# A change to a kernel

A Trainium2 kernel in raw Bass. Each change is traced through the code before it is run; then its result is given, and at the end why.

## The inputs

From the reference program:

~~~python
kernel_name = 'mk_conv_seq_d4_conv_nhwc768_r2_ee526c'
~~~

The reference program's inputs, by name, type and shape:

~~~text
x: float32 [2, 64, 64, 384]
L0_conv_w1: float32 [2, 8, 48, 48]
L0_conv_b1: float32 [2, 8, 48]
L0_conv_w2: float32 [2, 8, 48, 48]
L0_conv_b2: float32 [2, 8, 48]
L1_conv_ln1_g: float32 [384]
L1_conv_ln1_b: float32 [384]
L1_conv_ln2_g: float32 [384]
L1_conv_ln2_b: float32 [384]
L1_conv_w1: float32 [2, 8, 48, 48]
L1_conv_b1: float32 [2, 8, 48]
L1_conv_w2: float32 [2, 8, 48, 48]
L1_conv_b2: float32 [2, 8, 48]
L1_conv_mlp_w1: float32 [384, 1536]
L1_conv_mlp_b1: float32 [1536]
L1_conv_mlp_w2: float32 [1536, 384]
L1_conv_mlp_b2: float32 [384]
L2_conv_w1r: float32 [48, 48]
L2_conv_w1i: float32 [48, 48]
L2_conv_b1: float32 [48, 2]
L2_conv_w2r: float32 [48, 48]
L2_conv_w2i: float32 [48, 48]
L2_conv_b2: float32 [48, 2]
L3_conv_w1: float32 [8, 48, 48, 2]
L3_conv_b1: float32 [8, 48, 2]
L3_conv_w2: float32 [8, 48, 48, 2]
L3_conv_b2: float32 [8, 48, 2]
~~~

## The kernel

This version passes the check below. Parts that the changes do not touch are left out, as marked.

~~~python
from contextlib import ExitStack
import concourse.bass as bass
from concourse import mybir
ALU = mybir.AluOpType
ACT = mybir.ActivationFunctionType
F32 = mybir.dt.float32
F32R = mybir.dt.float32r
P = 128
BATCH, SIDE, CHANNELS = 2, 64, 384
BLOCKS, BLOCK = 8, 48
PAIR = 2 * BLOCK
PAIRS = CHANNELS // PAIR
HALF = SIDE // 2
HIDDEN = 4 * CHANNELS
KC, HC = CHANNELS // P, HIDDEN // P
# ... lines 16 to 18 left out
WPART = 2 * CHANNELS
WPARTS = KC * HIDDEN // WPART
# ... lines 21 to 24 left out
LAYERS = 4
SPAN = BATCH * HALF
CHAN = 8
# ... lines 28 to 45 stand in the diff
W_COLS = BIAS + 1
MINUS = ROWS
READY_SECOND = MINUS + BLOCK
READY_BIAS = READY_SECOND + PAIR
W_ALL = READY_BIAS + 1
W_STEPS = 6
class Layer:
    def __init__(self, index, kh, forward, inverse, act, shrink, norm):
        self.index, self.kh, self.forward, self.inverse = index, kh, forward, inverse
# ... lines 55 to 68 stand in the diff
        return slot, C_D2A if slot < BATCH else C_D2
LAYER = [Layer(0, SIDE, 1.0, 1.0 / SIDE, ACT.Relu, True, False),
         Layer(1, HALF, 1.0 / SIDE, 1.0, ACT.Gelu, False, True),
         Layer(2, SIDE, 1.0 / SIDE, 1.0, ACT.Relu, True, False),
         Layer(3, SIDE, 1.0 / SIDE, 1.0, ACT.Relu, True, False)]
SEGMENTS = [(0, BLOCKS), (BLOCKS, 2 * BLOCKS), (2 * BLOCKS, 4 * BLOCKS)]
UNITS = LAYERS * PAIRS
def layer_of(g):
    return LAYER[g // BLOCKS]
def groups_before(g):
    return sum(LAYER[n // BLOCKS].n for n in range(g))
GROUPS = [(g, t) for g in range(LAYERS * BLOCKS) for t in range(LAYER[g // BLOCKS].n)]
def spread_of(count):
# ... lines 82 to 109 stand in the diff
    return sum(TWINS * (2 if leads(n) else 4) for n in range(g)) + k * (2 if leads(g) else 4)
def z_shared_before(g, k=0):
    return sum(2 * TWINS for n in range(g) if leads(n)) + (2 * k if leads(g) else 0)
# ... lines 113 to 124 left out
def build(nc, x, consts, spectral, lncols, ln1, cols, w1, w2, b2, out):
    with ExitStack() as ctx:
        def sb(name, shape):
            return ctx.enter_context(nc.sbuf_tensor(name, shape, F32))
        def sbr(name, shape):
            return ctx.enter_context(nc.sbuf_tensor(name, shape, F32R))
        def sem(name):
            return ctx.enter_context(nc.semaphore(name))
        after = [nc.dram_tensor(f"after_{n}", (BATCH, SIDE * SIDE, CHANNELS), F32).ap() for n in range(4)]
        layer_in = [x, after[0], after[2], after[3]]
        layer_out = [after[0], after[1], after[3], out]
        const = sb("const", [P, C_COLS])
        lnrow = sb("lnrow", [P, 2, CHANNELS])
        colp = sb("colp", [P, HC + 2 * KC])
        stat = sb("stat", [P, 4, 6])
        mv = sb("mv", [P, SIDE, 2])
        rstd = sb("rstd", [P, SIDE])
        shift = sb("shift", [P, SIDE])
        lncol = sb("lncol", [P, 2, BLOCKS])
# ... lines 144 to 149 stand in the diff
        xs = [sb("xs0", [P, SIDE, PAIR])]
        with ExitStack() as scope:
            def sb(name, shape, dtype=F32):
                return scope.enter_context(nc.sbuf_tensor(name, shape, dtype))
            xs.extend([sb("xs1", [P, SIDE, PAIR]), sb("xs2", [P, SIDE, PAIR])])
            with nc.sbuf_tensor("wraw", [P, WPART], F32) as wraw:
                pass
# ... lines 157 to 167 stand in the diff
            def sb(name, shape, dtype=F32):
                return scope.enter_context(nc.sbuf_tensor(name, shape, dtype))
            om = sb("om", [P, 2, 4, CHANNELS])
# ... lines 171 to 185 left out
            gl = sb("gl", [P, 4, TOKENS], F32R)
            xh = sb("xh", [P, 2, 4, CHANNELS])
            mth[0] = sb("mth0", [P, KC, TOKENS], F32R)
# ... lines 189 to 197 stand in the diff
        x_loaded = [sem(f"x_loaded{n}") for n in range(3)]
        stored = [sem(f"stored{n}") for n in range(3)]
# ... lines 200 to 209 stand in the diff
        xt_ready = sem("xt_ready")
        st_done, mv_ready, rs_step, rstd_ready = sem("st_done"), sem("mv_ready"), sem("rs_step"), sem("rstd_ready")
        wpart_loaded, wpart_high = sem("wpart_loaded"), sem("wpart_high")
        w1_loaded, w1_low = sem("w1_loaded"), sem("w1_low")
        w2_loaded, w2_high, w2_low = sem("w2_loaded"), sem("w2_high"), sem("w2_low")
        m_loaded = [sem("m_loaded0"), sem("m_loaded1")]
        m_stored = [sem("m_stored0"), sem("m_stored1")]
        st2_done, mv2_ready, rs2_step, rstd2_ready = sem("st2_done"), sem("mv2_ready"), sem("rs2_step"), sem("rstd2_ready")
        xh_ready, skip_ready = sem("xh_ready"), sem("skip_ready")
        head_copied, tail_copied = sem("head_copied"), sem("tail_copied")
        turned, mt_ready, mt_high, mt_low = sem("turned"), sem("mt_ready"), sem("mt_high"), sem("mt_low")
        mm1_done, g_ready, g_high, g_low = sem("mm1_done"), sem("g_ready"), sem("g_high"), sem("g_low")
        mm2_done, om_ready = sem("mm2_done"), sem("om_ready")
        def basis(col, width=P):
            return const[:, col:col + width]
# ... lines 225 to 236 stand in the diff
            data = ps[j * SIDE:(j + 1) * SIDE, banks[0]:banks[1] + 1, :]
            return (to.rearrange("p (k b) c -> p k b c", b=BATCH),
                    data.rearrange("p b (c a k) -> p a k b c", a=2, k=HALF)[:, a])
# ... lines 240 to 244 left out
        block = ctx.enter_context(nc.Block())
        @block.sync
        def _(sp):
# ... lines 248 to 355 left out
        def _(pe):
            def f1(g, k):
                L = layer_of(g)
                chunk = CHUNKS * g + 2 * k + 1
                if L.norm and g == BLOCKS:
                    pe.wait_ge(rows_ready, SIDE)
                elif L.norm:
                    pe.wait_ge(xn_ready, chunk - CHUNKS * (BLOCKS + 1) + 1)
                else:
                    pe.wait_ge(xt_ready, chunk + 1 - (CHUNKS * BLOCKS if L.index > 1 else 0))
                free = z_before(g, k - 1 if leads(g) and k == TWINS - 1 else k)
                shared = z_shared_before(g, k - 1 if k == TWINS - 1 else 0)
                if free:
                    pe.wait_ge(z_ready, free)
                if shared:
                    pe.wait_ge(z_shared, shared)
# ... lines 372 to 377 stand in the diff
                        rows = slice(b * SIDE, (b + 1) * SIDE)
                        for j in range(2):
                            mm = pe.matmul(ps[j * SIDE:(j + 1) * SIDE, banks[b], c * SPAN:(c + 1) * SPAN],
                                           xn[rows, slot, first + j, :], const[rows, C_D1:C_D1 + SPAN],
                                           start=True, stop=True)
                mm.then_inc(f1_done, 1)
            def f2(g, t):
                L = layer_of(g)
                if t == 0:
                    pe.wait_ge(z_ready, z_before(g + 1))
                    if leads(g):
                        pe.wait_ge(z_shared, z_shared_before(g + 1))
                    if g == 0:
                        pe.wait_ge(s_second, 16)
                        pe.wait_ge(gap_clear, 1)
                start, size = L.groups[t]
                for n in range(size):
                    slot, col = L.column(start + n)
                    for a in range(2):
                        mm = pe.matmul(ps[a * SIDE:a * SIDE + BLOCK, F2_BANK, n * L.kh:(n + 1) * L.kh],
                                       z[:, g % 2, slot, :], basis(col + a * SIDE, L.kh), start=True, stop=True)
                mm.then_inc(f2_done, 1)
            def m1(g, t):
                L = layer_of(g)
# ... lines 402 to 407 left out
                for rows in (slice(0, SIDE), slice(SIDE, ROWS)):
                    mm = pe.matmul(ps[rows, M1_BANK, 0:width], w[unit % 2][0:MIX, g % 2, rows],
                                   zf[0:MIX, n % 2, 0:width], start=True, stop=True)
                mm.then_inc(m1_done, 1)
            def m2(g, t):
                L = layer_of(g)
                n = groups_before(g) + t
                pe.wait_ge(h_ready, n + 1)
                if n >= 2:
                    pe.wait_ge(u_ready, spread_of(n - 1))
                bank = M2_BANKS[n % 2]
# ... lines 419 to 424 stand in the diff
                        mm = pe.matmul(ps[b * SIDE:(b + 1) * SIDE, bank, p * PAIR:(p + 1) * PAIR],
                                       h[0:ROWS, n % 2, c * SIDE:(c + 1) * SIDE],
                                       mix[0:ROWS, g % 2, col:col + PAIR], start=True, stop=True)
                    mm.then_inc(m2_done, 1)
# ... lines 429 to 431 left out
                for q in range(size // BATCH):
                    for a in range(2):
                        col = READY_SECOND + a * BLOCK
                        mm = pe.matmul(ps[a * SIDE:(a + 1) * SIDE, bank, q * BLOCK:(q + 1) * BLOCK],
# ... lines 436 to 442 stand in the diff
                    if g == 0:
                        pe.wait_ge(s_const, 16)
# ... lines 445 to 474 stand in the diff
                for g in range(first, last):
                    L = layer_of(g)
                    for t in range(L.n):
                        if t:
# ... lines 479 to 521 stand in the diff
                if k >= 2:
                    pe.wait_ge(mt_ready, KC * r + k - 1 + i * (2 * KC))
                for j in range(4):
                    mm = pe.transpose(ps[:, TURN_BANKS[k % 2], j * P:(j + 1) * P],
                                      xh[:, r, j, k * P:(k + 1) * P], ident)
                mm.then_inc(turned, 1)
            def token_mlp():
                def first(r, i, n):
# ... lines 530 to 535 left out
                    for k in range(KC):
                        at = slice(k * HIDDEN + n * P, k * HIDDEN + (n + 1) * P)
                        for m, (a, b) in enumerate([(w1h, mth), (w1h, mtl), (w1l, mth)]):
                            mm = pe.matmul(ps[:, MM1_BANKS[n % 2], :], a[:, at], b[r][:, k, :],
                                           start=k == 0 and m == 0, stop=k == KC - 1 and m == 2)
                    mm.then_inc(mm1_done, 1)
                def second(r, i, n):
# ... lines 543 to 548 left out
                    for j in range(4):
                        part = slice(j * P, (j + 1) * P)
# ... lines 551 to 576 left out
        def _(act):
            def f1(g, k, pieces):
                act.wait_ge(f1_done, TWINS * g + k + 1)
                banks = LEAD_BANKS[k] if leads(g) else F1_BANKS
                for j, a in pieces:
                    to, data = spectrum_piece(g, k, j, a, banks)
                    act.activation(to, data, ACT.Copy, scale=layer_of(g).forward).then_inc(z_ready, 1)
# ... lines 584 to 591 left out
            def f2(g, t):
                L = layer_of(g)
                n = groups_before(g) + t
                act.wait_ge(f2_done, n + 1)
                width = L.groups[t][1] * L.kh
                to, data = zf[0:MIX, n % 2, 0:width], ps[0:MIX, F2_BANK, 0:width]
                if not L.norm:
                    act.activation(to, data, ACT.Copy).then_inc(zf_ready, 1)
                    return
                block = g - BLOCKS
                if g == BLOCKS and t == 0:
                    act.wait_ge(s_wts, 48)
                    act.wait_ge(col_ready, 1)
                done = act.activation(to, data, ACT.Identity, scale=lncol[0:MIX, 0, block:block + 1])
                if t:
                    done.then_inc(zf_ready, 1)
                else:
                    done.then_inc(zf_part, 1)
                    act.wait_ge(zf_part, block + 1)
                    step = slice(0, BATCH * L.kh, L.kh)
                    act.activation(zf[0:BLOCK, n % 2, step], ps[0:BLOCK, F2_BANK, step], ACT.Identity,
                                   scale=lncol[0:BLOCK, 0, block:block + 1],
                                   bias=lncol[0:BLOCK, 1, block:block + 1]).then_inc(zf_ready, 1)
            def m1(g, t):
                L = layer_of(g)
# ... lines 617 to 621 left out
            def m2(g, t):
                L = layer_of(g)
                act.wait_ge(m2_done, groups_before(g) + t + 1)
                bank = M2_BANKS[(groups_before(g) + t) % 2]
# ... lines 626 to 641 stand in the diff
            def spectral(first, last):
                if LAYER[first // BLOCKS].norm:
                    for r in range(SIDE):
# ... lines 645 to 647 left out
                for g in range(first, last):
                    L = layer_of(g)
                    for t in range(L.n):
                        late = at_slot(L.f1_at, t - 1) if g + 1 < last else []
# ... lines 652 to 657 stand in the diff
                            m1(g, t - 1)
# ... lines 659 to 682 stand in the diff
                            m2(g - 1, L.n - 1)
                        if g == 1 and 1 <= t <= WPARTS:
                            split(t - 1)
                g = last - 1
                m1(g, layer_of(g).n - 1)
# ... lines 688 to 694 stand in the diff
                act.wait_ge(turned, KC * r + k + 1 + i * (2 * KC))
                act.activation(mt[:, k, :], ps[:, TURN_BANKS[k % 2], :], ACT.Identity,
                               scale=colp[:, HC + k:HC + k + 1],
                               bias=colp[:, HC + KC + k:HC + KC + k + 1]).then_inc(mt_ready, 1)
            def token_mlp():
                def first(r, i, n):
# ... lines 701 to 705 left out
                    act.activation(gh[:, n % 4, :], g[:, n % 2, :], ACT.Copy).then_inc(g_high, 1)
# ... lines 707 to 711 left out
                def body(i, last):
                    tile(0, i, (1, i))
                    tile(1, i, None if last else (0, i + 1))
# ... lines 715 to 721 stand in the diff
                for n in range(HC // 2):
                    split_second(n)
# ... lines 724 to 736 left out
        def _(dve):
            def f1(g, k):
                dve.wait_ge(f1_done, TWINS * g + k + 1)
                for j, a in PIECES[2:4]:
                    to, data = spectrum_piece(g, k, j, a, LEAD_BANKS[k])
                    dve.tensor_scalar(to, data, layer_of(g).forward, None, ALU.mult).then_inc(z_shared, 1)
            def m2(g, t):
                L = layer_of(g)
                dve.wait_ge(m2_done, groups_before(g) + t + 1)
# ... lines 746 to 751 stand in the diff
                        dve.wait_ge(u_ready, spread_of(groups_before(g) + t))
                    dve.tensor_scalar(part, data, LAMBDA, -LAMBDA, ALU.min, ALU.max).then_inc(clamped, 1)
# ... lines 754 to 799 stand in the diff
                if n == CHUNKS:
                    dve.wait_ge(mv_ready, SIDE)
                    dve.wait_ge(rstd_ready, ROWCHUNKS)
                    dve.wait_ge(x_loaded[buffer_of(unit)], LOADS * (uses_before(unit) + 1))
                if k == 0 and g % 2 == 0:
                    dve.wait_ge(x_loaded[buffer_of(unit)], LOADS * (uses_before(unit) + 1))
                dve.wait_ge(sum_ready, n - RING + 1)
                to = xn[:, n % RING]
                mean = mv[:, :, 0].unsqueeze(1).to_broadcast([P, CHAN, SIDE])
                dve.tensor_tensor(to, channels(g, k), mean, ALU.subtract).then_inc(centred, 1)
                dve.wait_ge(centred, n - CHUNKS + 1)
                dve.tensor_tensor(to, to, rstd[:, :].unsqueeze(1).to_broadcast([P, CHAN, SIDE]),
                                  ALU.mult).then_inc(xn_ready, 1)
            def split_first(n):
# ... lines 814 to 818 left out
                dve.tensor_tensor(low, raw, high, ALU.subtract).then_inc(w1_low, 1)
            def spectral(first, last):
                norm = LAYER[first // BLOCKS].norm
                for k in range(TWINS):
                    f1(first, k)
                if norm:
                    for n in range(CHUNKS, CHUNKS + AHEAD):
                        centre(n)
# ... lines 827 to 861 stand in the diff
                    normalise(0, 0)
            def statistics(r, i):
                dve.wait_ge(m_loaded[r], 16 * BATCH + i * (16 * BATCH))
                for j in range(4):
                    dve.bn_stats(stat[:, j, :], xm[:, r, j, :]).then_inc(st2_done, 1)
                dve.wait_ge(st2_done, 4 * (r + 1) + i * 8)
                dve.tensor_copy(counts[:, :], stat[:, :, 0])
                for j in range(4):
                    dve.bn_aggr(mv2[:, r, j, :], stat[:, j, :]).then_inc(mv2_ready, 1)
# ... lines 871 to 927 left out
        def _(pool):
# ... lines 929 to 1009 left out
                    if g == 1:
                        weights(1)
# ... lines 1012 to 1020 stand in the diff
            spectral(*SEGMENTS[1])
            weights(2 * PAIRS + 1)
# ... lines 1023 to 1025 left out
def host_constants():
    import numpy as np
    n, f = np.arange(SIDE), 2 * np.pi / SIDE
    half = np.arange(HALF)
    col = np.stack([np.cos(f * np.outer(n, half)), -np.sin(f * np.outer(n, half))], 1)
    col[:, 1, 0] = (-1.0) ** n
# ... lines 1032 to 1039 stand in the diff
    d2a, d2b = np.block([[c, -s], [o, o]]), np.block([[o, o], [c, -s]])
    d5 = np.block([[c, s], [-s, c]])
    d5h = np.concatenate([d5[0:HALF], d5[SIDE:SIDE + HALF], np.zeros((SIDE, P))], 0)
# ... lines 1043 to 1049 left out
def pack_spectral(w1, b1, w2, b2, one):
    import numpy as np
    t = np.zeros((BLOCKS, P, W_COLS), np.float32)
    for row in range(2):
        rows = slice(row * SIDE, row * SIDE + BLOCK)
        for to in range(2):
# ... lines 1056 to 1064 left out
    for row in range(2):
# ... lines 1066 to 1103 left out
~~~

## The check

Each version is built for the chip and then run in the instruction-level simulator with its race detector on. The run must end, and the outputs must be finite and agree with the reference within bounds. A version can fail by a data race, a semaphore race, a deadlock, NaN or inf, wrong values, a read of memory that it has not written, or a refusal by the build. The simulator fills memory that was never written with NaN and refuses most reads of bytes that still belong to an earlier tile. The race detector takes semaphore waits and drains, with what follows from them, as order. Queue order serves between TensorE's matmuls and transposes, except in the row-tile case below; on another engine it does not order a compute instruction's write after an earlier compute instruction's read, whatever the distance. It also counts as data races, when nothing orders them, two engines on one PSUM bank and 32-partition quadrant, reads included; two matmuls from different row tiles of one tiling mode into one bank and quadrant; and two Pool instructions in which different Q7 cores both read or both write the same 16 partitions, the cores being counted from each operand's start partition. A wait on an engine's compute instruction covers its earlier compute instructions. Most reads of SBUF or PSUM bytes last written under another tensor's name are refused, padding included.

## Change 1, to the kernel above

~~~diff
--- before.py
+++ after.py
@@ -28,18 +28,22 @@
 CHUNKS = BLOCK // CHAN
 TWINS = CHUNKS // 2
 PIECES = ((0, 0), (0, 1), (1, 1), (1, 0))
+BURST_ROWS, BURST_PART = 32, 16
+BURSTS = SIDE // BURST_ROWS
 ROWCHUNK = 8
 ROWCHUNKS = SIDE // ROWCHUNK
 PARTS = 4
 PART_ROWS = SIDE // PARTS
 COLS = 8
 RING = CHUNKS
-AHEAD = 3
+AHEAD = 2
 STATS = PAIRS + 1
 SIGNS = 5
 C_D1 = 0
 C_D2, C_D2A, C_D2B, C_SIGN = [SPAN + P * n for n in range(4)]
-C_ID, C_D5, C_D5H, C_D6, C_COLS = [C_SIGN + SIGNS + P * n for n in range(5)]
+C_ID, C_D5, C_D5H, C_D6 = [C_SIGN + SIGNS + P * n for n in range(4)]
+C_COLS = C_D6 + 2 * SIDE
+TWO = BLOCK // 2
 ROWS = ONE_ROW + 1
 MIX = SIDE + BLOCK
 SECOND, BIAS = ROWS, ROWS + PAIR
@@ -55,14 +59,14 @@
         self.act, self.shrink, self.norm = act, shrink, norm
         self.full = kh == SIDE
         self.spread = 2 * BATCH if self.full else BATCH
-        self.first_rows = 1 if self.full else 0
+        self.first_burst = 1 if self.full else 0
         sizes = [6, 8, 8, 8, 8, 8, 8, 6, 6] if self.full else [16] * 4
         starts = [sum(sizes[:n]) for n in range(len(sizes))]
         self.groups = list(zip(starts, sizes))
         self.n = len(sizes)
-        self.f1_at = [0, 3, 6] if self.full else [0, 1, 2]
-        self.centre_at = [0, 0, 1, 2, 2, 3]
-        self.f5_at = [2, 3, 4, 5, 6, 7] if self.full else [1, 1, 2, 2, 3, 3]
+        self.f1_at = [2, 4, 6] if self.full else [1, 2, 3]
+        self.centre_at = [0, 1, 1, 2, 3, 3]
+        self.f5_at = [2, 3, 4, 5, 6, 6] if self.full else [1, 1, 2, 2, 3, 3]
     def column(self, slot):
         if slot >= SPAN:
             return slot - SPAN, C_D2B
@@ -82,28 +86,21 @@
     return sum(layer_of(g).spread for g, _ in GROUPS[:count])
 def imag_of(count):
     return sum(BATCH for g, _ in GROUPS[:count] if layer_of(g).norm)
-def drains(g, k):
-    last = [b for _, b in SEGMENTS if g < b][0]
-    return g == last - 1 or g == last - 2 and k >= layer_of(g).first_rows
-ROW_CHUNKS = [(g, k) for g in range(LAYERS * BLOCKS) for k in range(ROWCHUNKS)]
-def row_bank(g, k):
-    return 1 if drains(g, k) and k % 2 else 0
-def rows_to_clear(g, k):
-    n = ROWCHUNKS * g + k
-    earlier = [m for m in range(n) if row_bank(*ROW_CHUNKS[m]) == row_bank(g, k)]
-    return earlier[-1] + 1 if earlier else 0
+def segment_of(g):
+    return [segment for segment in SEGMENTS if segment[0] <= g][-1]
+def full_before(g):
+    return sum(layer_of(n).full for n in range(g))
 def shrunk_before(g):
     return sum(LAYER[n // BLOCKS].n for n in range(g) if LAYER[n // BLOCKS].shrink)
 def buffer_of(unit):
     return unit % 3 if unit < 2 * PAIRS else (unit - 2 * PAIRS) % 3
 def uses_before(unit):
     return sum(buffer_of(n) == buffer_of(unit) for n in range(unit))
-def rows_at(g, t):
+def bursts_at(g, t):
     if not layer_of(g).full:
-        return [(g - 2, 2 * t), (g - 2, 2 * t + 1)]
-    if t == layer_of(g).n - 1:
-        return [(g - 1, 0)]
-    return [(g - 2, t + 1)] if t < ROWCHUNKS - 1 else []
+        return [(g - 2, r) for r in range(BURSTS)] if t == 0 else []
+    return {1: [(g - 2, 1)], layer_of(g).n - 1: [(g - 1, 0)]}.get(t, [])
+STATS_AT = {0: (0, 1), 2: (2,), 3: (3,), 4: (4,), 5: (5,), 6: (6,), 7: (7,)}
 def leads(g):
     return any(g == first for first, _ in SEGMENTS)
 def z_before(g, k=0):
@@ -144,6 +141,7 @@
         mv2 = sb("mv2", [P, 2, 4, 2])
         rstd2 = sb("rstd2", [P, 2, 4])
         power = sb("power", [P, 1])
+        turned_last = sb("turned_last", [P, 2, BLOCK])
         eps = sb("eps", [P, 1])
         counts = sb("counts", [P, 4])
         w1h = sbr("w1h", [P, KC * HIDDEN])
@@ -157,11 +155,12 @@
             st = sb("st", [P, SIDE, STATS, 6])
             xn = sb("xn", [P, RING, CHAN, SIDE])
             z = sb("z", [P, 2, SPAN, BLOCK])
-            u = sb("u", [P, 2, BLOCK, SPAN + BATCH])
+            u = sb("u", [P, 2, BATCH, TWO, 2, HALF])
+            last = sb("last", [P, 2, BATCH, BLOCK])
             zf = sb("zf", [P, 2, COLS * SIDE])
             h = sb("h", [P, 2, COLS * SIDE])
             clamp = sb("clamp", [P, COLS * BLOCK])
-            v = sb("v", [P, 2, SIDE, BLOCK])
+            v = sb("v", [P, 2, BATCH, SIDE, TWO])
             wstage = sb("wstage", [P, 2, 2, W_COLS])
             w = [sb(f"w{n}", [P, 2, W_ALL]) for n in range(2)]
         with ExitStack() as scope:
@@ -189,9 +188,9 @@
             mtl[0] = sb("mtl0", [P, KC, TOKENS], F32R)
             gh = sb("gh", [P, 4, TOKENS], F32R)
         ps = ctx.enter_context(nc.psum_tensor("ps", [P, 8, 512], F32))
-        F1_BANKS, M2_BANKS, F6_BANKS = (0, 1), (4, 7), (6, 0)
-        F2_BANK, M1_BANK, F5_BANK = 2, 3, 5
-        LAST_BANKS = (F5_BANK, M1_BANK)
+        F1_BANKS, M2_BANKS, F5_BANKS = (0, 1), (4, 7), (5, 6)
+        F2_BANK, M1_BANK = 2, 3
+        BURST_BANKS, LAST_BURST_BANKS = (*F1_BANKS, *F5_BANKS), (M1_BANK, *M2_BANKS, F1_BANKS[0])
         LEAD_BANKS = (F1_BANKS, (6, 7), F1_BANKS)
         TURN_BANKS, MM1_BANKS, MM2_BANKS = (6, 7), (4, 5), (0, 1, 2, 3)
         s_first, s_second, s_const, s_wts = sem("s_first"), sem("s_second"), sem("s_const"), sem("s_wts")
@@ -200,10 +199,11 @@
         x_first = sem("x_first")
         w_loaded, w_ready = [sem("w_loaded0"), sem("w_loaded1")], sem("w_ready")
         f1_done, f2_done, m1_done, m2_done = sem("f1_done"), sem("f2_done"), sem("m1_done"), sem("m2_done")
-        f5_done, f6_done = sem("f5_done"), sem("f6_done")
+        f5_done, f6_half, f6_done = sem("f5_done"), sem("f6_half"), sem("f6_done")
         z_ready, zf_ready, h_ready = sem("z_ready"), sem("zf_ready"), sem("h_ready")
         clamped, u_ready, v_ready = sem("clamped"), sem("u_ready"), sem("v_ready")
-        res_ready, gap_clear, u_clear = sem("res_ready"), sem("gap_clear"), sem("u_clear")
+        res_ready, gap_clear = sem("res_ready"), sem("gap_clear")
+        last_ready, last_done, last_kept, v_whole = sem("last_ready"), sem("last_done"), sem("last_kept"), sem("v_whole")
         u_imag, z_shared = sem("u_imag"), sem("z_shared")
         centred, xn_ready, rows_ready, sum_ready = sem("centred"), sem("xn_ready"), sem("rows_ready"), sem("sum_ready")
         gained, zf_part, u_part, col_ready = sem("gained"), sem("zf_part"), sem("u_part"), sem("col_ready")
@@ -225,12 +225,25 @@
         ident = basis(C_ID)
         LOADS = 16 * BATCH * PARTS
         TURN_AT = 8
+        LAST_AT, LAST_SLOT, LAST_MOVES = COLS * BLOCK, 2, 16 * 2 * BATCH
         def image(a, b, first, rows, unit):
             i = unit % PAIRS
             return a[b].rearrange("(h w) c -> w h c", w=SIDE)[:, first:first + rows, i * PAIR:(i + 1) * PAIR]
-        def residual(g, first, rows):
-            n = g % 2
-            return xs[buffer_of(g // 2)][:, first:first + rows, n * BLOCK:(n + 1) * BLOCK]
+        def residual(g, first, half):
+            channel = g % 2 * BLOCK + half * TWO
+            return xs[buffer_of(g // 2)][:, first:first + BURST_PART, channel:channel + TWO]
+        def modes(g, rows, b, start, size):
+            return u[rows, g % 2, b].rearrange("p t j k -> p j t k")[:, :, :, start // BATCH:min(start + size, SPAN) // BATCH]
+        def inverse_bank(g, k):
+            if g + 1 < segment_of(g)[1]:
+                return F5_BANKS[k % 2]
+            return (M1_BANK, M2_BANKS[groups_before(g + 1) % 2])[k % 2]
+        def last_bank(g):
+            if g + 1 < segment_of(g)[1]:
+                return M2_BANKS[(groups_before(g + 1) + LAST_SLOT) % 2]
+            return M2_BANKS[(groups_before(g + 1) - 1) % 2]
+        def burst_banks(g, r):
+            return LAST_BURST_BANKS if r and g + 1 == segment_of(g)[1] else BURST_BANKS
         def spectrum_piece(g, k, j, a, banks):
             first = 2 * k * CHAN + j
             to = z[a * SIDE:(a + 1) * SIDE, g % 2, :, first:first + 2 * CHAN - 1:2]
@@ -372,6 +385,8 @@
                 banks = LEAD_BANKS[k] if leads(g) else F1_BANKS
                 if leads(g) and g and k == 1:
                     pe.wait_ge(res_ready, ROWCHUNKS * g)
+                if k == 0 and g - 3 >= segment_of(g)[0]:
+                    pe.wait_ge(res_ready, ROWCHUNKS * (g - 3) + 6)
                 for c in range(CHAN):
                     slot, first = (chunk - 1 + c // (CHAN // 2)) % RING, c % (CHAN // 2) * 2
                     for b in range(BATCH):
@@ -419,6 +434,8 @@
                 mix = w[g // 2 % 2]
                 start, size = L.groups[t]
                 if L.full:
+                    if t == LAST_SLOT and g > segment_of(g)[0]:
+                        f5_last(g - 1)
                     for c in range(size):
                         p, b = c // BATCH, c % BATCH
                         col = READY_SECOND if start + c < SPAN else MINUS
@@ -436,7 +453,16 @@
                                        h[0:ROWS, n % 2, q * SIDE:(q + 1) * SIDE],
                                        mix[0:ROWS, g % 2, col:col + BLOCK], start=True, stop=True)
                 mm.then_inc(m2_done, 1)
-            def f5(g, k, bank=F5_BANK, reuse=1):
+            def f5_last(g):
+                pe.wait_ge(last_ready, 2 * BATCH * full_before(g + 1))
+                bank = last_bank(g)
+                if g + 1 == segment_of(g)[1]:
+                    pe.wait_ge(u_ready, spread_of(groups_before(g + 1)))
+                for b in range(BATCH):
+                    mm = pe.matmul(ps[b * SIDE:(b + 1) * SIDE, bank, LAST_AT:LAST_AT + BLOCK],
+                                   basis(C_D5 + SIDE, SIDE), last[:, g % 2, b, :], start=True, stop=True)
+                mm.then_inc(last_done, 1)
+            def f5(g, k):
                 L = layer_of(g)
                 n = CHUNKS * g + k
                 if k == 0:
@@ -445,30 +471,48 @@
                     pe.wait_ge(u_ready, spread_of(groups_before(g + 1)))
                     if L.norm:
                         pe.wait_ge(u_imag, imag_of(groups_before(g + 1)))
-                    if L.norm and g % BLOCKS < 2:
-                        pe.wait_ge(u_clear, 2)
-                if n >= reuse:
-                    pe.wait_ge(v_ready, n + 1 - reuse)
+                if k < 2 and g - 1 >= segment_of(g)[0] and g + 1 < segment_of(g)[1]:
+                    pe.wait_ge(res_ready, ROWCHUNKS * (g - 1) + 7 + k)
+                if n >= 2:
+                    pe.wait_ge(v_ready, n - 1)
+                b, bank = k // TWINS, inverse_bank(g, k)
                 for c in range(CHAN):
+                    first = k % TWINS * CHAN + c
                     for a in range(2):
                         mm = pe.matmul(ps[a * SIDE:(a + 1) * SIDE, bank, c * SIDE:(c + 1) * SIDE],
-                                       u[:, g % 2, k * CHAN + c, BATCH * a:BATCH * a + SPAN],
+                                       u[:, g % 2, b, first].rearrange("p j k -> p (j k)"),
                                        basis((C_D5 if L.full else C_D5H) + a * SIDE, SIDE),
                                        start=True, stop=True)
                 mm.then_inc(f5_done, 1)
-            def f6(g, k):
-                n = ROWCHUNKS * g + k
-                if k == 0:
+            def f6(g, r):
+                first, last = segment_of(g)
+                column = C_D6 if layer_of(g).full else C_D6 + SIDE
+                if r == 0:
                     pe.wait_ge(v_ready, CHUNKS * (g + 1))
-                clear = rows_to_clear(g, k)
-                if clear:
-                    pe.wait_ge(res_ready, clear)
-                rows = slice(k * ROWCHUNK, (k + 1) * ROWCHUNK)
-                for a in range(2):
-                    mm = pe.matmul(ps[a * SIDE:(a + 1) * SIDE, F6_BANKS[row_bank(g, k)], 0:ROWCHUNK * BLOCK],
-                                   basis(C_D6 + a * SIDE, SIDE), v[:, g % 2, rows, :].rearrange("p h c -> p (h c)"),
-                                   start=True, stop=True)
-                mm.then_inc(f6_done, 1)
+                    if layer_of(g).full:
+                        pe.wait_ge(v_whole, LAST_MOVES * full_before(g + 1))
+                    if g + 1 == last:
+                        pe.wait_ge(res_ready, ROWCHUNKS * g)
+                    elif layer_of(g).full:
+                        pe.wait_ge(z_ready, z_before(min(g + 3, last)))
+                elif g + 1 == last:
+                    pe.wait_ge(res_ready, ROWCHUNKS * g + 1)
+                else:
+                    pe.wait_ge(res_ready, ROWCHUNKS * g + 4)
+                for step in range(2):
+                    if step:
+                        pe.wait_ge(f6_half, BURSTS * g + r + 1)
+                    for n, bank in enumerate(burst_banks(g, r)):
+                        part, half = n // 2, n % 2
+                        a = part ^ step
+                        quadrant = slice((2 * a + half) * HALF, (2 * a + half + 1) * HALF)
+                        rows = slice(r * BURST_ROWS + part * BURST_PART, r * BURST_ROWS + (part + 1) * BURST_PART)
+                        for b in range(BATCH):
+                            mm = pe.matmul(ps[b * SIDE:(b + 1) * SIDE, bank, 0:BURST_PART * TWO],
+                                           const[quadrant, column:column + SIDE],
+                                           v[quadrant, g % 2, b, rows, :].rearrange("p h c -> p (h c)"),
+                                           start=step == 0, stop=step == 1)
+                    mm.then_inc(f6_done if step else f6_half, 1)
             def spectral(first, last):
                 for k in range(TWINS):
                     f1(first, k)
@@ -479,43 +523,37 @@
                             m1(g, t - 1)
                         elif g > first:
                             m1(g - 1, layer_of(g - 1).n - 1)
-                        rows = [r for r in rows_at(g, t) if r[0] >= first]
+                        bursts = [r for r in bursts_at(g, t) if r[0] >= first]
                         ahead = at_slot(L.f1_at, t) if g + 1 < last else []
                         behind = at_slot(L.f5_at, t) if g > first else []
                         if not L.full:
-                            for r in rows[0:1]:
-                                f6(*r)
-                        f2(g, t)
-                        if L.full:
-                            for r in rows:
-                                f6(*r)
                             for k in ahead:
                                 f1(g + 1, k)
-                        for k in behind[0:1]:
-                            f5(g - 1, k)
-                        if not L.full:
-                            for r in rows[1:]:
-                                f6(*r)
+                        f2(g, t)
+                        for r in bursts[0:1]:
+                            f6(*r)
+                        if L.full:
                             for k in ahead:
                                 f1(g + 1, k)
-                        for k in behind[1:]:
+                        for k in behind:
                             f5(g - 1, k)
                         if t:
                             m2(g, t - 1)
                         elif g > first:
                             m2(g - 1, layer_of(g - 1).n - 1)
+                        for r in bursts[1:]:
+                            f6(*r)
                 g = last - 1
                 m1(g, layer_of(g).n - 1)
-                for k in range(L.first_rows, 4):
-                    f6(g - 1, k)
+                for r in range(L.first_burst, BURSTS):
+                    f6(g - 1, r)
                 m2(g, layer_of(g).n - 1)
-                f6(g - 1, 4)
                 for k in range(CHUNKS):
-                    if k < 3:
-                        f6(g - 1, 5 + k)
-                    f5(g, k, LAST_BANKS[k % 2], 2)
-                for k in range(ROWCHUNKS):
-                    f6(g, k)
+                    f5(g, k)
+                    if k == 1 and L.full:
+                        f5_last(g)
+                for r in range(BURSTS):
+                    f6(g, r)
             def turn(r, i, k):
                 if k == 0:
                     pe.wait_ge(xh_ready, 4 * (r + 1) + i * 8)
@@ -626,16 +664,25 @@
                 start, size = L.groups[t]
                 for b in range(BATCH):
                     part = slice(SIDE + b * HALF, SIDE + (b + 1) * HALF)
-                    act.activation(u[HALF:SIDE, g % 2, :, start + b:start + size:BATCH],
-                                   ps[part, bank, 0:size // BATCH * BLOCK].rearrange("p (s c) -> p c s", c=BLOCK),
+                    act.activation(modes(g, slice(HALF, SIDE), b, start, size),
+                                   ps[part, bank, 0:size // BATCH * BLOCK].rearrange("p (s j t) -> p j t s", j=2, t=TWO),
                                    ACT.Copy).then_inc(u_imag, 1)
-            def f5(g, k, bank=F5_BANK):
+            def f5(g, k):
                 act.wait_ge(f5_done, CHUNKS * g + k + 1)
                 if k == 0 and g >= 2:
-                    act.wait_ge(f6_done, ROWCHUNKS * (g - 1))
-                act.activation(v[:, g % 2, :, k * CHAN:(k + 1) * CHAN],
-                               ps[:, bank, :].rearrange("p (c h) -> p h c", h=SIDE), ACT.Copy,
+                    act.wait_ge(f6_done, BURSTS * (g - 1))
+                first = k % TWINS * CHAN
+                act.activation(v[:, g % 2, k // TWINS, :, first:first + CHAN],
+                               ps[:, inverse_bank(g, k), :].rearrange("p (c h) -> p h c", h=SIDE), ACT.Copy,
                                scale=layer_of(g).inverse).then_inc(v_ready, 1)
+            def place_last(g):
+                act.wait_ge(v_ready, CHUNKS * (g + 1))
+                act.wait_ge(last_kept, full_before(g + 1))
+                for b in range(BATCH):
+                    for j in range(2):
+                        row = SIDE + j * HALF
+                        act.dma_start(v[row:row + 1, g % 2, b], turned_last[b * SIDE:(b + 1) * SIDE, g % 2, j * TWO:(j + 1) * TWO]
+                                      ).then_inc(v_whole, 16)
             def split(m):
                 act.wait_ge(wpart_loaded, 16 * (m + 1))
                 act.activation(w1h[:, m * WPART:(m + 1) * WPART], wraw[:, :], ACT.Copy).then_inc(wpart_high, 1)
@@ -652,6 +699,8 @@
                         ahead = at_slot(L.f1_at, t) if g + 1 < last else []
                         behind = at_slot(L.f5_at, t) if g > first else []
                         if L.full:
+                            if t == L.f5_at[-1] + 1 and g > first:
+                                place_last(g - 1)
                             for k in late:
                                 f1(g + 1, k, PIECES[2:3])
                         if t:
@@ -659,24 +708,19 @@
                         elif g > first:
                             m1(g - 1, layer_of(g - 1).n - 1)
                         if not L.full:
-                            for k in late:
-                                f1(g + 1, k, PIECES[2:4])
+                            for k in ahead:
+                                f1(g + 1, k, PIECES[0:2])
                         f2(g, t)
                         if L.full:
                             for k in late:
                                 f1(g + 1, k, PIECES[3:4])
                             for k in ahead:
                                 f1(g + 1, k, PIECES[0:2])
-                        for k in behind[0:1]:
+                        else:
+                            for k in ahead:
+                                f1(g + 1, k, PIECES[2:4])
+                        for k in behind:
                             f5(g - 1, k)
-                        if not L.full:
-                            for k in ahead:
-                                f1(g + 1, k, PIECES[0:1])
-                        for k in behind[1:]:
-                            f5(g - 1, k)
-                        if not L.full:
-                            for k in ahead:
-                                f1(g + 1, k, PIECES[1:2])
                         if L.norm and t:
                             m2(g, t - 1)
                         elif L.norm and g > first:
@@ -688,7 +732,9 @@
                 if layer_of(g).norm:
                     m2(g, layer_of(g).n - 1)
                 for k in range(CHUNKS):
-                    f5(g, k, LAST_BANKS[k % 2])
+                    f5(g, k)
+                if layer_of(g).full:
+                    place_last(g)
             def turn(r, i, k):
                 if r == 0 and k == 0 and first_of(i):
                     act.wait_ge(s_wts, 48)
@@ -715,7 +761,7 @@
                 def split_second(n):
                     at = slice(n * CHANNELS, (n + 1) * CHANNELS)
                     act.activation(w2h[:, at], w2raw[:, at], ACT.Copy).then_inc(w2_high, 1)
-                act.wait_ge(res_ready, ROWCHUNKS * (2 * BLOCKS - 1) + 1)
+                act.wait_ge(res_ready, ROWCHUNKS * (2 * BLOCKS - 1) + 2)
                 act.activation(xm[:, 0, :, CHANNELS - PAIR:], xs[buffer_of(2 * PAIRS - 1)][:, 0:4, :],
                                ACT.Copy).then_inc(head_copied, 1)
                 act.wait_ge(w2_loaded, 16)
@@ -746,6 +792,8 @@
                 bank = M2_BANKS[(groups_before(g) + t) % 2]
                 start, size = L.groups[t]
                 if L.full:
+                    if t == LAST_SLOT and g > segment_of(g)[0]:
+                        f5_last(g - 1)
                     pairs = size // BATCH
                     part, data = clamp[:, 0:pairs * PAIR], ps[:, bank, 0:pairs * PAIR]
                     if groups_before(g) + t:
@@ -754,46 +802,57 @@
                     dve.wait_ge(clamped, shrunk_before(g) + t + 1)
                     for b, a in ((0, 0), (0, 1), (1, 1), (1, 0)):
                         mine, to = slice(b * SIDE, (b + 1) * SIDE), slice(a * SIDE, (a + 1) * SIDE)
-                        whole, limited = (d[mine].rearrange("p (s a c) -> p a c s", a=2, c=BLOCK)[:, a]
+                        if start + size > SPAN:
+                            whole, limited = (d[mine, (pairs - 1) * PAIR + a * BLOCK:][:, 0:BLOCK] for d in (ps[:, bank, 0:pairs * PAIR], clamp[:, 0:pairs * PAIR]))
+                            dve.tensor_tensor(last[to, g % 2, b, :], whole, limited, ALU.subtract).then_inc(last_ready, 1)
+                        kept = (min(start + size, SPAN) - start) // BATCH
+                        whole, limited = (d[mine].rearrange("p (s a j t) -> p a j t s", a=2, j=2, t=TWO)[:, a, :, :, 0:kept]
                                           for d in (data, part))
-                        dve.tensor_tensor(u[to, g % 2, :, start + b:start + size:BATCH], whole, limited,
-                                          ALU.subtract).then_inc(u_ready, 1)
+                        dve.tensor_tensor(modes(g, to, b, start, size), whole, limited, ALU.subtract).then_inc(u_ready, 1)
                     return
                 for b in range(BATCH):
                     data = ps[b * HALF:(b + 1) * HALF, bank, 0:size // BATCH * BLOCK]
-                    dve.tensor_copy(u[0:HALF, g % 2, :, start + b:start + size:BATCH],
-                                    data.rearrange("p (s c) -> p c s", c=BLOCK)).then_inc(u_ready if t else u_part, 1)
+                    dve.tensor_copy(modes(g, slice(0, HALF), b, start, size),
+                                    data.rearrange("p (s j t) -> p j t s", j=2, t=TWO)).then_inc(u_ready if t else u_part, 1)
                 if t == 0:
                     block = g - BLOCKS
                     if block == 0:
                         dve.wait_ge(s_wts, 48)
                     dve.wait_ge(u_part, BATCH * (block + 1))
-                    mean = u[0:1, g % 2, :, 0:BATCH]
-                    offset = lnrow[0:1, 1, block * BLOCK:(block + 1) * BLOCK].unsqueeze(2).to_broadcast([1, BLOCK, BATCH])
-                    dve.scalar_tensor_tensor(mean, offset, float(SIDE), mean, ALU.mult, ALU.add).then_inc(u_ready, BATCH)
-            def f6(g, k):
-                n = ROWCHUNKS * g + k
-                L = layer_of(g)
-                if L.norm and k == 0:
+                    offset = lnrow[0:1, 1, block * BLOCK:(block + 1) * BLOCK].rearrange("p (j t) -> p j t", j=2)
+                    for b in range(BATCH):
+                        mean = u[0:1, g % 2, b, :, :, 0].rearrange("p t j -> p j t")
+                        dve.scalar_tensor_tensor(mean, offset, float(SIDE), mean, ALU.mult, ALU.add).then_inc(u_ready, 1)
+            def f5_last(g):
+                dve.wait_ge(last_done, full_before(g + 1))
+                if full_before(g) >= 2:
+                    dve.wait_ge(v_whole, LAST_MOVES * (full_before(g) - 1))
+                dve.tensor_scalar(turned_last[:, g % 2, :], ps[:, last_bank(g), LAST_AT:LAST_AT + BLOCK], layer_of(g).inverse, None,
+                                  ALU.mult).then_inc(last_kept, 1)
+            def f6(g, r):
+                if layer_of(g).norm and r == 0:
                     dve.wait_ge(sum_ready, CHUNKS * (g - BLOCKS + 1))
-                dve.wait_ge(f6_done, n + 1)
-                to = residual(g, k * ROWCHUNK, ROWCHUNK)
-                dve.tensor_tensor(to, ps[:, F6_BANKS[row_bank(g, k)], 0:ROWCHUNK * BLOCK].rearrange("p (h c) -> p h c", c=BLOCK),
-                                  to, ALU.add).then_inc(res_ready, 1)
+                dve.wait_ge(f6_done, BURSTS * g + r + 1)
+                for n, bank in enumerate(burst_banks(g, r)):
+                    to = residual(g, r * BURST_ROWS + n // 2 * BURST_PART, n % 2)
+                    dve.tensor_tensor(to, ps[:, bank, 0:BURST_PART * TWO].rearrange("p (h c) -> p h c", c=TWO),
+                                      to, ALU.add).then_inc(res_ready, 1)
+            def row_statistics(g, k):
                 last = g >= BLOCKS - 2
-                if L.index == 0 and (g % 2 or last):
-                    dve.wait_ge(res_ready, n + 1)
-                    if g == 1 and k == 0:
-                        dve.wait_ge(wpart_high, WPARTS)
+                if g % 2 == 0 and not last:
+                    return
+                dve.wait_ge(res_ready, ROWCHUNKS * g + 2 * (k // 2 + 1))
+                if g == 1 and k == 0:
+                    dve.wait_ge(wpart_high, WPARTS)
+                for r in range(k * ROWCHUNK, (k + 1) * ROWCHUNK):
+                    data = xs[buffer_of(g // 2)][:, r, :]
+                    if last:
+                        data = data[:, g % 2 * BLOCK:(g % 2 + 1) * BLOCK]
+                    dve.bn_stats(st[:, r, g - PAIRS + 1 if last else g // 2, :], data).then_inc(st_done, 1)
+                if g == BLOCKS - 1:
+                    dve.wait_ge(st_done, (STATS - 1) * SIDE + (k + 1) * ROWCHUNK)
                     for r in range(k * ROWCHUNK, (k + 1) * ROWCHUNK):
-                        data = xs[buffer_of(g // 2)][:, r, :]
-                        if last:
-                            data = data[:, g % 2 * BLOCK:(g % 2 + 1) * BLOCK]
-                        dve.bn_stats(st[:, r, g - PAIRS + 1 if last else g // 2, :], data).then_inc(st_done, 1)
-                    if g == BLOCKS - 1:
-                        dve.wait_ge(st_done, (STATS - 1) * SIDE + (k + 1) * ROWCHUNK)
-                        for r in range(k * ROWCHUNK, (k + 1) * ROWCHUNK):
-                            dve.bn_aggr(mv[:, r, :], st[:, r].rearrange("p a b -> p (a b)")).then_inc(mv_ready, 1)
+                        dve.bn_aggr(mv[:, r, :], st[:, r].rearrange("p a b -> p (a b)")).then_inc(mv_ready, 1)
             def centre(n):
                 g, k = BLOCKS + n // CHUNKS, n % CHUNKS
                 unit = g // 2
@@ -827,35 +886,42 @@
                 for g in range(first, last):
                     L = layer_of(g)
                     for t in range(L.n):
-                        rows = [r for r in rows_at(g, t) if r[0] >= first]
+                        bursts = [r for r in bursts_at(g, t) if r[0] >= first]
                         ahead = [CHUNKS * (g + 1 - first) + k + AHEAD for k in at_slot(L.centre_at, t)] if norm else []
                         ahead = [n for n in ahead if n < CHUNKS * (last - first)]
-                        for r in rows[0:1]:
+                        for n in ahead:
+                            centre(n)
+                        for r in bursts[0:1]:
                             f6(*r)
-                        for n in ahead[0:1]:
-                            centre(n)
-                        for r in rows[1:]:
-                            f6(*r)
-                        for n in ahead[1:]:
-                            centre(n)
+                        if L.index == 0 and g - 2 >= first:
+                            for k in STATS_AT.get(t, ()):
+                                row_statistics(g - 2, k)
                         if t:
                             m2(g, t - 1)
                         elif g > first:
                             m2(g - 1, layer_of(g - 1).n - 1)
+                        for r in bursts[1:]:
+                            f6(*r)
                         if norm:
                             n = 2 * (L.n * (g - last + 2) + t) - L.n
                             if 0 <= n < HC:
                                 split_first(n)
                                 split_first(n + 1)
                 g = last - 1
-                for k in range(L.first_rows, 4):
-                    f6(g - 1, k)
                 m2(g, layer_of(g).n - 1)
-                for k in range(4, ROWCHUNKS):
-                    f6(g - 1, k)
-                for k in range(ROWCHUNKS):
-                    f6(g, k)
-                    if norm and k == 2:
+                for r in range(L.first_burst, BURSTS):
+                    f6(g - 1, r)
+                if L.full:
+                    f5_last(g)
+                if L.index == 0:
+                    for k in range(ROWCHUNKS):
+                        row_statistics(g - 1, k)
+                for r in range(BURSTS):
+                    f6(g, r)
+                    if L.index == 0:
+                        for k in range(r * ROWCHUNKS // BURSTS, (r + 1) * ROWCHUNKS // BURSTS):
+                            row_statistics(g, k)
+                    if norm and r == 0:
                         dve.wait_ge(head_copied, 1)
                         statistics(0, 0)
                 if norm:
@@ -1012,9 +1078,6 @@
             spectral(*SEGMENTS[0])
             pool.wait_ge(s_wts, 48)
             pool.tensor_scalar(lncol[:, 1, :], lncol[:, 1, :], float(SIDE), None, ALU.mult).then_inc(col_ready, 1)
-            pool.wait_ge(f5_done, CHUNKS * BLOCKS)
-            for n in range(2):
-                pool.memset(u[0:SIDE, n, :, SPAN:], 0.0).then_inc(u_clear, 1)
             for k in range(ROWCHUNKS):
                 root(k)
             weights(PAIRS + 1)
@@ -1032,8 +1095,9 @@
     d1 = np.tile(col.reshape(SIDE, SPAN), (BATCH, 1))
     inv = 2 * col.transpose(1, 2, 0)
     inv[:, 0] /= 2
-    inv[1] = np.roll(inv[1], -1, 0)
-    d6 = np.einsum("akw,bd->akbdw", inv, np.eye(BATCH)).reshape(P, P)
+    cut = inv.copy()
+    cut[1, 0] = 0
+    d6 = np.concatenate([np.repeat(t[:, None], 2, 1).reshape(P, SIDE) for t in (inv, cut)], 1)
     c, s = np.cos(f * np.outer(n, n)), np.sin(f * np.outer(n, n))
     o = np.zeros((SIDE, SIDE))
     d2 = np.block([[c, -s], [s, c]])
~~~

### Trace

1. The diff, in order.
 - Constants: BURST_ROWS 32, BURST_PART 16 (so BURSTS = 2); AHEAD 3→2; C_COLS = C_D6+128; TWO = 24.
 - Layer: `first_burst`, `f1_at`, `centre_at`, `f5_at`.
 - Helpers: `bursts_at` and `STATS_AT` replace `rows_at`, `drains` and `row_bank`.
 - SBUF: `turned_last` and `last` added; `u` and `v` reshaped.
 - PSUM: F5 banks (5,6); BURST_BANKS (0,1,5,6); LAST_BURST_BANKS (3,4,7,0).
 - Semaphores: `f6_half`, `last_ready`, `last_done`, `last_kept`, `v_whole` added; `u_clear` dropped.
 - PE: `f1` gains a `res_ready` wait; `f5_last` is new; `f5` and `f6` are rewritten; loop and tail reordered.
 - ACT: `f5`, `place_last` (four DMAs), loop order.
 - DVE: `m2`, `f5_last`, `f6`, `row_statistics`, loop and tail order.
 - Pool: the `u` memset is gone. Host: `d6` is two 64-column tables.

2. Layout of `u` and `v`. `f5` uses `u[:, g % 2, b, first]` flattened to (j k) = 64 columns as its stationary operand, so output partition a*64 + j*32 + k holds mode k of channel half j. Quadrant 2a+half in `f6` is exactly that group. `d6` reshapes (2,2,32,64) to (128,64), so its rows agree. The output is [w, 16*24 = 384 columns], matching `residual`. For the normalised layer `cut[1, 0] = 0` replaces the zeroed extra slot, and the data multiplied by it is finite.

3. Does `f6` race over row tiles? In step 0, banks n=0..3 take quadrants 0,1,2,3; in step 1, quadrants 2,3,0,1. Each bank receives two row tiles. `pe.wait_ge(f6_half, BURSTS * g + r + 1)` separates them, and the increment sits on the last matmul of step 0. The Trainium skill's PSUM page says `first_mm` clears only the written quadrants of the bank; b=0 and b=1 write different quadrants, so step 1 accumulates correctly. Closed.

4. Nyquist path. The last full group has start 60, size 6, kept 2, and its third pair goes to `last`, with four `last_ready` increments = 2*BATCH. `f5_last` writes columns 384..431 of an M2 bank whose m2 data ends by column 384. DVE reads it after `last_done`. `turned_last[:, g % 2]` is rewritten only after `v_whole` reaches 64*(full_before(g)-1), which covers the DMAs of g-2. Can the DMAs of g and g+1 be in flight together and blur `v_whole`? `place_last(g+1)` waits for the `v_ready` of f5(g+1), and PE issues that after f6(g,0), which waited for the DMAs of g. No.

5. Bank reuse in a full segment. f6(g,1), in loop g+2 at t=1, waits for res 8g+4. f5(g+1,0) on bank 5 waits for 8g+7, and f5(g+1,1) on bank 6 for 8g+8; the DVE order of banks is 0,1,5,6, so the counts fit. f1(g+3,0) waits for 8g+6, covering banks 0 and 1. f6(g,0) waits for `z_before(min(g + 3, last))`, whose last pieces ACT issues at t=7 against t=8. Closed.

6. Tail of a full segment, last = 8. PE runs m1(7,8), f6(6,1), m2(7,8). f6(6,1) waits for res 8*6+4 = 52. DVE ran f6(6,0) in loop 7 at t=8, before its tail, so 52 is reached. DVE then runs m2(7,8) and f6(6,1). The orders fit because `first_burst` is 1. f6(7,1) waits for 57, which frees bank 0; banks 3, 4 and 7 are free through `v_ready` and `v_whole`.

7. Loop of the normalised segment, g = 8..15. `bursts_at` gives both bursts of g-2 at t=0. PE runs f2(g,0), f6(g-2,0), m2(g-1,3), f6(g-2,1). DVE runs f6(g-2,0), m2(g-1,3), f6(g-2,1). f6(g-2,1) waits for 8(g-2)+4, supplied by DVE's first burst, which precedes its m2. This works. `centre`: the preamble does n=6,7; loop 8 does 8 at t=0, 9,10 at t=1, 11 at t=2, ahead of f1(9,k) at t=1,2,3. In loop 15 the bursts are (13,0) and (13,1), bringing `res_ready` to 8*14 = 112.

8. Tail of the normalised segment, last = 16, g = 15, `first_burst` = 0. PE code: `m1(g, layer_of(g).n - 1)`, then `for r in range(L.first_burst, BURSTS): f6(g - 1, r)`, then `m2(g, layer_of(g).n - 1)`. So PE runs m1(15,3), f6(14,0), f6(14,1), m2(15,3). For f6(14,1), r is 1 and g+1 = 15 is not 16, so the branch is `pe.wait_ge(res_ready, ROWCHUNKS * g + 4)`, that is 116.

9. Who raises `res_ready` from 112 to 116? The printed increments are only in DVE `f6`, here f6(14,0). The DVE tail is `m2(g, layer_of(g).n - 1)` first, then `for r in range(L.first_burst, BURSTS): f6(g - 1, r)`. The removed lines `for k in range(L.first_rows, 4): f6(g - 1, k)` had stood before that m2.

10. Can DVE's m2(15,3) pass first? Its opening line is `dve.wait_ge(m2_done, groups_before(g) + t + 1)` = groups_before(15)+4. PE increments `m2_done` once per m2 call; m2(15,2), in loop 15 at t=3, brings it to groups_before(15)+3. The missing increment belongs to m2(15,3), which stands after f6(14,1) in the PE stream. PE therefore waits for DVE's f6(14,0), and DVE waits for PE's m2(15,3). Each engine stands at a wait in its own stream, so the other instruction is never reached. No other caller runs f6(14,0): `bursts_at` would give it only at g=16, whose segment filter `r[0] >= first` drops it.

11. Remaining places. The lead f1(8,0) on banks 0 and 1 waits for `rows_ready`, whose increments stand in lines left out. `head_copied` waits for 8*15+2, matching rows 0..15 in two halves. `place_last` gives a [1,64,24] destination and a [64,24] source; the element counts agree, and the Trainium skill does not say whether shapes must match.

12. Weighing. The layer 0 accesses traced show no race, and the DMA shape is only a small build risk. The circular wait at the end of the normalised segment is certain on every schedule, since both sides are fixed program orders. The forecast is that the run stops there, with PE at `res_ready` 116 and DVE at `m2_done`.

Verdict before the run: it deadlocks (chance of passing: 3 in 100).

### Result

The version deadlocked.

~~~text
DeadlockException: Deadlock detected!
simulate(): machine quiescent with 50 timeline(s) still parked — deadlock:
  core 0 I-19146: parked on SemWait { wait: SyncWait { sync_type: semaphore, id: 117, ant_name: Some("m2_done"), wait_mode: sem_ge_imm, wait_value: Some(104), wait_reg: None }, receive_overhead_ns: 8 }
  core 0 I-22390: parked on SemWait { wait: SyncWait { sync_type: semaphore, id: 117, ant_name: Some("m2_done"), wait_mode: sem_ge_imm, wait_value: Some(104), wait_reg: None }, receive_overhead_ns: 7 }
  core 0 I-24788: parked on SemWait { wait: SyncWait { sync_type: semaphore, id: 117, ant_name: Some("m2_done"), wait_mode: sem_ge_imm, wait_value: Some(104), wait_reg: None }, receive_overhead_ns: 35 }
[cut]
~~~

## Trying a fix

Steps 8 to 10 found this fault. The three printed lines, the rest being cut, wait for `m2_done` 104 = 72 + 28 + 4, the count of m2(15,3). The repair can put DVE's f6(14,0) before that wait, as PE does; swapping DVE's tail calls does so.

~~~diff
--- before.py
+++ after.py
@@ -909,7 +909,7 @@
                                 split_first(n + 1)
                 g = last - 1
-                m2(g, layer_of(g).n - 1)
                 for r in range(L.first_burst, BURSTS):
                     f6(g - 1, r)
+                m2(g, layer_of(g).n - 1)
                 if L.full:
                     f5_last(g)
~~~

DVE's f6(14,0) now brings `res_ready` to 116, PE issues f6(14,1) and then m2(15,3), and `m2_done` reaches 104. In the full tails PE also issues f6(g - 1, 1) before m2, so the new order fits there. No count or space changes. The risk is a second fault in the parts that the stop hid: the hand-over to the token MLP, whose loads and waits are mostly left out, and layers 2 and 3. Chance of passing: 77 in 100.

The patched version passed the check.

The run confirms that the wait is gone and that no second fault follows in the check; the patched version was not run on a chip. The patch cures the fault. In the full tails it also puts DVE's `f6(g - 1, 1)` before `m2`, which this fault did not need, and it gives up the changed order there. Moving PE's `m2` between the two bursts in the normalised tail is another place to mend.

## Why change 1 failed

An engine runs its stream in order, as the code lays it out, so a wait is hopeless when its increment stands behind a wait on this engine's own later call. The old kernel's DVE ran `for k in range(L.first_rows, 4): f6(g - 1, k)` before that `m2`. A chip would hang too: the waits are unsatisfiable, which the Trainium skill's debugging-hangs page lists as a cause.

The trace in hindsight. The forecast of the trace was right, and steps 8 to 10 decided it. One clause of step 10 is false: `bursts_at` would not give (14, 0) at g=16, because group 16 is a full one and gets (14, 1) at t=1 and (15, 0) at t=8; the conclusion stands, since no loop body runs `f6(14,0)`. PE's stop at `res_ready`, named in step 12, is not in the printed message and rests on the code. Step 11 left two doubts: `rows_ready`, whose increments are in left-out lines, and the shapes in `place_last`. Neither line is touched by the repair, and the patched version passed, so both doubts close for the check.

To carry over. When a change reorders or coarsens calls in the hand-written tail of a pipelined kernel, list each engine's calls there for every segment type and check that no wait needs an increment placed, directly or through other engines, behind a wait on this engine's own later call.
